# A change to a kernel

A Trainium2 kernel in Tile for eight cores. Each change is traced through the code before it is run; then its result is given, and at the end why.

## The inputs

From the reference program:

~~~python
kernel_name = 'mk_decoder_postln_d1_seqx_r4_56c701'
~~~

The reference program's inputs, by name, type and shape, before any split over the cores:

~~~text
x: bfloat16 [1, 2048, 256]
ctx_1024: bfloat16 [1, 1601, 256]
L0_attn_Wq: bfloat16 [64, 256]
L0_attn_Wk: bfloat16 [64, 256]
L0_attn_Wv: bfloat16 [64, 256]
L0_attn_Wo: bfloat16 [256, 64]
L0_xattn_Wq: bfloat16 [256, 1024]
L0_xattn_Wkv: bfloat16 [256, 2048]
L0_xattn_Wout: bfloat16 [1024, 256]
L0_xattn_bout: bfloat16 [256]
L0_ffn_w1_w: bfloat16 [1024, 256]
L0_ffn_w1_s: bfloat16 [1024]
L0_ffn_w2_w: bfloat16 [1024, 256]
L0_ffn_w2_s: bfloat16 [1024]
L0_ffn_h1_w: bfloat16 [1024, 1024]
L0_ffn_h1_s: bfloat16 [1024]
L0_ffn_h2_w: bfloat16 [1024, 1024]
L0_ffn_h2_s: bfloat16 [1024]
L0_ffn_w3_w: bfloat16 [256, 1024]
L0_ffn_w3_s: bfloat16 [256]
~~~

## The kernel

This version passes the check below.

~~~python
import numpy as np
import concourse.bass as bass
import concourse.tile as tile
from concourse import mybir
from concourse.expressions import smin
BF = mybir.dt.bfloat16
F32 = mybir.dt.float32
AF = mybir.ActivationFunctionType
OP = mybir.AluOpType
ET = mybir.EngineType
AX = ("core_a", "core_b", "hbm")
NCTX = 1601
D = 256
H = 1024
ROWS = 256
EXW = 72
def input_shard_spec():
    return {"x": (None, AX, None), "L0_xattn_Wkv": (AX, None)}
def _table():
    t = np.zeros((8, 16), np.float32)
    for r in range(8):
        t[r, 0:8] = np.arange(8) < r
        t[r, 8] = -float(256 * r - min(256 * r, NCTX - 256))
        t[r, 9] = float(NCTX - 256 * r)
    return t
def kernel(tc, ins, outs):
    nc = tc.nc
    out = outs[0]
    x, ctx = ins["x"], ins["ctx_1024"]
    wq, wk, wv, wo = (ins["L0_attn_W" + c] for c in "qkvo")
    xwkv, xwout, xbout = ins["L0_xattn_Wkv"], ins["L0_xattn_Wout"], ins["L0_xattn_bout"]
    w1, w2, h1, h2, w3 = (ins["L0_ffn_%s_w" % n] for n in ("w1", "w2", "h1", "h2", "w3"))
    s1, s2, sh1, sh2, s3 = (ins["L0_ffn_%s_s" % n] for n in ("w1", "w2", "h1", "h2", "w3"))
    table = nc.inline_tensor(_table(), name="rank_table")
    with (
        tc.sbuf_pool(name="sb", bufs=1) as sb,
        tc.psum_pool(name="ps", bufs=1) as pp,
        tc.manual_schedule(engines={ET.PE, ET.Activation, ET.DVE, ET.Pool, ET.SP}),
    ):
        def bank(i, name, dt=F32):
            return pp.tile([128, 512 if dt == F32 else 1024], dt, name=name, tag="b%d" % i, bufs=1)
        def T(shape, dt, name, **kw):
            return sb.tile(shape, dt, name=name, **kw)
        def transpose(dst, src, n=128):
            nc.tensor.transpose(dst, src, ident[:, 0:n])
        dif = T([128, 2, ROWS], F32, "dif")
        nc.gpsimd.iota(dif[:], pattern=[[-128, 2], [1, ROWS]], base=0, channel_multiplier=-1,
                       allow_small_or_imprecise_dtypes=True)
        xo = T([128, 2, D], BF, "xo")
        nc.sync.dma_start(out=xo[:], in_=x[0].rearrange("(j p) d -> p j d", p=128))
        wn = T([128, 3, D], BF, "wn")
        for i, w in enumerate((wk, wv, wq)):
            nc.sync.dma_start(out=wn[0:64, i, :], in_=w[:, :])
        xwv = T([128, H], BF, "xwv")
        nc.sync.dma_start(out=xwv[0:32, :], in_=xwkv[:, H : 2 * H])
        xwo = T([128, 8, D], BF, "xwo")
        nc.sync.dma_start(out=xwo[:], in_=xwout[:, :].rearrange("(b p) d -> p b d", p=128))
        won = T([128, 2, 128], BF, "won")
        nc.sync.dma_start(out=won[:, :, 0:64], in_=wo[:, :].rearrange("(j p) k -> p j k", p=128))
        bo = T([128, D], BF, "bo")
        nc.gpsimd.memset(bo[:], 0.0)
        nc.sync.dma_start(out=bo[0:1, :], in_=xbout[None, :])
        scn = T([128, 128], BF, "scn")
        nc.gpsimd.memset(scn[:], 0.0)
        for i, s in enumerate((s1, s2, sh1, sh2)):
            nc.sync.dma_start(out=scn[8 * i : 8 * i + 8, :], in_=s.rearrange("(b p) -> b p", p=128))
        s3b = T([128, D], BF, "s3b")
        nc.sync.dma_start(out=s3b[:], in_=s3[None, :].to_broadcast([128, D]))
        zt = T([128, 512], BF, "zt")
        nc.vector.memset(zt[:], 0.0)
        eps = T([128, 1], F32, "eps")
        nc.vector.memset(eps[:], 1e-5)
        junk = T([128, 1], F32, "junk")
        nc.scalar.activation(junk[:], eps[:], AF.Exp)
        pid = nc.scalar.partition_id()
        tab = T([128, 16], F32, "tab")
        nc.scalar.dma_start(out=tab[:], in_=table[bass.ds(pid, 1), :].to_broadcast([128, 16]))
        ctxa = T([128, 2, D], BF, "ctxa")
        nc.scalar.dma_start(out=ctxa[:], in_=ctx[0, bass.ds(smin(pid * 256, NCTX - 256), 256), :].rearrange(
            "(j p) d -> p j d", p=128))
        nc.vector.memset(wn[64:128], 0.0)
        ident = T([128, 128], BF, "ident")
        nc.vector.tensor_scalar(ident[:], dif[:, 0, 0:128], 0.0, None, op0=OP.is_equal)
        kf = T([128, 2, 128], BF, "kf")
        nc.vector.memset(kf[:, :, 64:128], 0.0)
        vo = T([128, 2, 65], BF, "vo")
        nc.vector.memset(vo[:, :, 64:65], 1.0)
        nc.vector.memset(xwv[32:64, :], 0.0)
        nc.gpsimd.memset(xwv[64:128, :], 0.0)
        imask = T([128, 8, 128], BF, "imask")
        nc.vector.memset(imask[:], 0.0)
        c128 = T([128, 128], BF, "c128")
        nc.vector.memset(c128[:], 1.0 / 128)
        ones = T([128, 256], BF, "ones")
        nc.vector.memset(ones[:], 1.0)
        nc.vector.memset(won[:, :, 64:128], 0.0)
        xwvT = T([128, 384], BF, "xwvT")
        nc.vector.memset(xwvT[:, 256:384], 0.0)
        woT = T([65, D + 1], BF, "woT")
        nc.vector.memset(woT[:], 0.0)
        nc.vector.memset(woT[64:65, D : D + 1], 1.0)
        cmask = T([128, 384], BF, "cmask")
        ex = T([128, 8, EXW], BF, "ex")
        M = T([128, 2, D], BF, "M")
        every = [T([128, 8, D], BF, "every%d" % j) for j in range(2)]
        pw = bank(7, "pw")
        def warm(n, cols=128):
            for _ in range(n):
                nc.tensor.matmul(pw[:, 0:cols], zt[:, 0:128], zt[:, 0:cols], start=True, stop=True)
        with tc.collective(
            replica_groups=[list(range(8))], shared_outs=[ex[:], M[:]], sems=2
        ) as cc:
            warm(4, 512)
            xoT = T([128, 2, ROWS], BF, "xoT")
            wT = T([128, 3, 2, 64], BF, "wT")
            px_ = [bank(k, "px_%d" % k, BF) for k in range(2)]
            for k in range(2):
                for j in range(2):
                    transpose(px_[k][:, j * 128 : j * 128 + 128], xo[:, j, k * 128 : k * 128 + 128])
            pwT = [bank(2 + i, "pwT%d" % i, BF) for i in range(3)]
            for i in range(2):
                for k in range(2):
                    transpose(pwT[i][:, k * 64 : k * 64 + 64], wn[:, i, k * 128 : k * 128 + 128], 64)
            nc.vector.tensor_copy(xoT[:, 0, :], px_[0][:, 0:256])
            nc.scalar.copy(wT[:, 0].rearrange("p k c -> p (k c)"), pwT[0][:, 0:128])
            nc.scalar.copy(xoT[:, 1, :], px_[1][:, 0:256])
            nc.vector.tensor_copy(wT[:, 1].rearrange("p k c -> p (k c)"), pwT[1][:, 0:128])
            for k in range(2):
                transpose(pwT[2][:, k * 64 : k * 64 + 64], wn[:, 2, k * 128 : k * 128 + 128], 64)
            warm(2)
            pk, pv = bank(5, "pk"), bank(6, "pv")
            for j in range(2):
                o = pk[:, j * 64 : j * 64 + 64]
                nc.tensor.matmul(o, c128[:], ones[:, 0:64], start=True, stop=False)
                for k in range(2):
                    nc.tensor.matmul(o, xoT[:, k, j * 128 : j * 128 + 128], wT[:, 0, k, :],
                                     start=False, stop=(k == 1))
            for j in range(2):
                for k in range(2):
                    nc.tensor.matmul(pv[:, j * 64 : j * 64 + 64], xoT[:, k, j * 128 : j * 128 + 128],
                                     wT[:, 1, k, :], start=(k == 0), stop=(k == 1))
            negone = T([128, 1], F32, "negone")
            nc.gpsimd.memset(negone[:], -1.0)
            ke = T([128, 128], F32, "ke")
            nc.scalar.activation(ke[:], pk[:, 0:128], AF.Exp, bias=negone[:])
            nc.scalar.copy(wT[:, 2].rearrange("p k c -> p (k c)"), pwT[2][:, 0:128])
            rm = T([128, 2], BF, "rm")
            nc.vector.tensor_copy(vo[:, :, 0:64], pv[:, 0:128].rearrange("p (j c) -> p j c", j=2))
            nc.vector.tensor_scalar(rm[:], dif[:, :, 0], tab[:, 8:9], None, op0=OP.is_le)
            nc.vector.scalar_tensor_tensor(kf[:, :, 0:64], ke[:].rearrange("p (j c) -> p j c", j=2), 1.0,
                                           pk[:, 0:128].rearrange("p (j c) -> p j c", j=2),
                                           op0=OP.min, op1=OP.max)
            pq = bank(0, "pq")
            for k in range(2):
                nc.tensor.matmul(pq[0:64, 0:256], wT[:, 2, k, :], xoT[:, k, :], start=(k == 0), stop=False)
            nc.tensor.matmul(pq[0:64, 0:256], c128[:, 0:64], ones[:], start=False, stop=True)
            cperm = ctxa[:].rearrange("p j (c b) -> p j b c", b=2)
            psum_c = bank(1, "psum_c")
            for b in range(2):
                for j in range(2):
                    nc.tensor.matmul(psum_c[:, b : b + 1], cperm[:, j, b], rm[:, j : j + 1],
                                     start=(j == 0), stop=(j == 1))
            pS = bank(2, "pS")
            for j in range(2):
                nc.tensor.matmul(pS[:, 0:65], kf[:, j, :], vo[:, j, :], start=(j == 0), stop=(j == 1))
            pay = T([128, EXW], BF, "pay")
            nc.vector.memset(pay[:], 0.0)
            nc.vector.tensor_copy(pay[:, 66:68], psum_c[:, 0:2])
            nc.vector.tensor_copy(pay[:, 0:65], pS[:, 0:65])
            nc.gpsimd.tensor_tensor(imask[:, :, 0:64], ident[:, 0:64].unsqueeze(1).to_broadcast([128, 8, 64]),
                                    tab[:, 0:8].unsqueeze(2).to_broadcast([128, 8, 64]), op=OP.mult)
            cc.remote_dma_broadcast_einops(ex[:], pay[:], remote_sem=cc.sems[0], repeat="R p f -> S p R f")
            cc.wait_inc(cc.sems[0], 16, acquire=[ex[:]])
            pxw = bank(3, "pxw", BF)
            for ib in range(8):
                transpose(pxw[:, ib * 32 : ib * 32 + 32], xwv[:, ib * 128 : ib * 128 + 128], 32)
            nc.scalar.copy(xwvT[:, 0:256], pxw[:, 0:256])
            qT = T([128, ROWS], BF, "qT")
            nc.gpsimd.memset(qT[:], 0.0)
            qe = T([64, 256], F32, "qe")
            nc.scalar.activation(qe[:], pq[0:64, 0:256], AF.Exp, bias=negone[0:64])
            nc.scalar.activation(junk[:], eps[:], AF.Sqrt)
            pkT = bank(4, "pkT", BF)
            for j in range(2):
                transpose(pkT[:, j * 128 : j * 128 + 128], kf[:, j, :])
            kT = T([128, ROWS], BF, "kT")
            nc.vector.tensor_copy(kT[:], pkT[:, 0:256])
            nc.vector.scalar_tensor_tensor(qT[0:64, :], qe[:], 1.0, pq[0:64, 0:256], op0=OP.min, op1=OP.max)
            nc.vector.tensor_scalar(cmask[:, 0:256], dif[:, 0, 0:256], 0.0, None, op0=OP.is_ge)
            nc.vector.tensor_scalar(cmask[:, 256:384], dif[:, 0, 0:128], 0.0, None, op0=OP.is_ge)
            pw_ = bank(6, "pw_", BF)
            for j in range(2):
                transpose(pw_[:, j * 128 : j * 128 + 128], won[:, j, :])
            pa = bank(5, "pa")
            nc.tensor.matmul(pa[:, 0:256], kT[:, 0:128], qT[:], start=True, stop=True)
            nc.tensor.matmul(pa[:, 256:384], kT[:, 128:256], qT[:, 128:256], start=True, stop=True)
            aT = T([128, 384], BF, "aT")
            nc.vector.tensor_tensor(aT[:], pa[:, 0:384], cmask[:], op=OP.mult)
            nc.vector.tensor_copy(woT[0:64, 0:D], pw_[0:64, 0:D])
            sel = T([128, 2, ROWS], BF, "sel")
            nc.gpsimd.tensor_scalar(sel[:], dif[:], tab[:, 8:9], None, op0=OP.is_equal)
            pM = bank(3, "pM")
            for ib in range(8):
                nc.tensor.matmul(pM[:, 0:256], xwvT[:, ib * 32 : ib * 32 + 128], xwo[:, ib, :],
                                 start=(ib == 0), stop=(ib == 7))
            mine = T([32, D], BF, "mine")
            nc.scalar.copy(mine[:], pM[0:32, 0:256])
            cc.remote_dma_broadcast_einops(M[:], mine[:], remote_sem=cc.sems[1],
                                           repeat="R (q b) d -> S (R q) b d", sizes={"b": 2})
            cc.wait_inc(cc.sems[1], 16, acquire=[M[:]])
        w1T = T([128, 2, H], BF, "w1T")
        w2T = T([128, 2, H], BF, "w2T")
        h1T = T([128, 8, H], BF, "h1T")
        h2T = T([128, 8, H], BF, "h2T")
        w3T = T([128, 8, D], BF, "w3T")
        for c in range(2):
            sl = slice(c * 512, (c + 1) * 512)
            for w, wT_ in ((w1, w1T), (w2, w2T)):
                nc.sync.dma_start_transpose(out=wT_[:, :, sl], in_=w[sl, :])
        for w, wT_ in ((h1, h1T), (h2, h2T)):
            for c in range(2):
                sl = slice(c * 512, (c + 1) * 512)
                nc.sync.dma_start_transpose(out=wT_[:, :, sl], in_=w[sl, :])
        nc.sync.dma_start_transpose(out=w3T[:], in_=w3[:, :])
        pc = bank(2, "pc")
        for b in range(2):
            for j in range(2):
                nc.tensor.matmul(pc[:, b * 256 : b * 256 + 256], cperm[:, j, b], sel[:, j, :],
                                 start=(j == 0), stop=(j == 1))
        csel = T([128, 2, ROWS], F32, "csel")
        nc.scalar.copy(csel[:], pc[:, 0:512].rearrange("p (b s) -> p b s", b=2))
        thr = T([128, 1], F32, "thr")
        nc.gpsimd.tensor_tensor(thr[:], tab[:, 9:10], dif[:, 0, 0:1], op=OP.add)
        mmean = T([128, ROWS], F32, "mmean")
        nc.gpsimd.tensor_scalar(mmean[:], dif[:, 0, :], thr[:], 1.0 / NCTX, op0=OP.is_ge, op1=OP.mult)
        pP = bank(4, "pP")
        for r in range(8):
            nc.tensor.matmul(pP[:, 0:65], imask[:, r, :], ex[:, r, 0:65], start=(r == 0), stop=(r == 7))
        S = T([128, 65], BF, "S")
        nc.vector.tensor_copy(S[:], pP[:, 0:65])
        meanT = T([128, 2], F32, "meanT")
        nc.vector.tensor_reduce(meanT[:], ex[:, :, 66:68].rearrange("p r c -> p c r"),
                                axis=mybir.AxisListType.X, op=OP.add)
        ctxT = T([128, 2, ROWS], BF, "ctxT")
        cm = T([128, 2, ROWS], F32, "cm")
        for b in range(2):
            nc.gpsimd.tensor_scalar(cm[:, b, :], mmean[:], meanT[:, b : b + 1], None, op0=OP.mult)
        nc.gpsimd.tensor_tensor(ctxT[:], cm[:], csel[:], op=OP.add)
        pn = bank(0, "pn")
        nc.tensor.matmul(pn[0:65, 0:256], vo[:, 0, :], aT[:, 0:256], start=True, stop=False)
        nc.tensor.matmul(pn[0:65, 128:256], vo[:, 1, :], aT[:, 256:384], start=False, stop=False)
        nc.tensor.matmul(pn[0:65, 0:256], S[:], qT[:], start=False, stop=True)
        nT = T([65, 256], BF, "nT")
        po = [bank(5 + j, "po%d" % j) for j in range(2)]
        for j in range(2):
            js = slice(j * 128, j * 128 + 128)
            nc.scalar.copy(nT[:, js], pn[0:65, js])
            nc.tensor.matmul(po[j][:, 0 : D + 1], nT[:, js], woT[:], start=True, stop=True)
        psc = bank(4, "psc", BF)
        transpose(psc[:, 0:32], scn[:], 32)
        sc = T([128, 32], F32, "sc")
        px = [bank(3, "px0"), bank(1, "px1")]
        for j in range(2):
            nc.tensor.matmul(px[j][:, 0:256], ones[:, 0:128], bo[:], start=True, stop=False)
            for b in range(2):
                nc.tensor.matmul(px[j][:, 0:256], ctxT[:, b, j * 128 : j * 128 + 128], M[:, b, :],
                                 start=False, stop=(b == 1))
        x1 = [T([128, D], F32, "x1_%d" % j) for j in range(2)]
        z = [T([128, D], BF, "z%d" % j) for j in range(2)]
        x2 = T([128, 2, D], BF, "x2")
        x2T = T([128, 2, ROWS], BF, "x2T")
        den, e1, rs = ([T([128, 1], F32, "%s%d" % (n, j)) for j in range(2)] for n in ("den", "e1", "rs"))
        mv = {}
        def stats(src, tag, bias, r):
            st = T([128, 6], F32, tag + "st")
            mv[tag] = T([128, 2], F32, tag + "mv")
            nc.vector.bn_stats(st[:], src)
            nc.vector.bn_aggr(mv[tag][:], st[:])
            nc.scalar.activation(r[:], mv[tag][:, 1:2], AF.Sqrt, bias=bias)
        def a1(j):
            nc.vector.tensor_scalar(den[j][:], po[j][:, D : D + 1], 1e-6, None, op0=OP.add)
            nc.vector.scalar_tensor_tensor(x1[j][:], xo[:, j, :], den[j][:], po[j][:, 0:D], op0=OP.mult, op1=OP.add)
            nc.vector.scalar_tensor_tensor(e1[j][:], den[j][:], 1e-5, den[j][:], op0=OP.mult, op1=OP.mult)
            stats(x1[j][:], "a%d" % j, e1[j][:], rs[j])
        def a2(j):
            nc.vector.reciprocal(rs[j][:], rs[j][:])
            nc.vector.scalar_tensor_tensor(z[j][:], x1[j][:], rs[j][:], px[j][:, 0:256], op0=OP.mult, op1=OP.add)
            stats(z[j][:], "b%d" % j, eps[:], rs[j])
        def a3(j):
            nc.vector.reciprocal(rs[j][:], rs[j][:])
            nc.vector.tensor_scalar(x2[:, j, :], z[j][:], mv["b%d" % j][:, 0:1], rs[j][:],
                                    op0=OP.subtract, op1=OP.mult)
            js = slice(j * 128, j * 128 + 128)
            pt = [bank((0, 5)[j] + k * 2, "pt%d%d" % (j, k), BF) for k in range(2)]
            for k in range(2):
                transpose(pt[k][:, 0:128], x2[:, j, k * 128 : k * 128 + 128])
            nc.scalar.copy(x2T[:, 0, js], pt[0][:, 0:128])
            nc.vector.tensor_copy(x2T[:, 1, js], pt[1][:, 0:128])
        a1(0)
        a1(1)
        nc.vector.tensor_copy(sc[:], psc[:, 0:32])
        warm(6, 512)
        a2(0)
        a2(1)
        a3(0)
        rot = [3]
        def nb():
            rot[0] = (rot[0] + 1) % 7
            return rot[0]
        ha = T([128, 8, ROWS], BF, "ha")
        hb = T([128, 8, ROWS], BF, "hb")
        hc = T([128, 8, ROWS], BF, "hc")
        def glu(hf):
            s = slice(hf * 128, hf * 128 + 128)
            for o in range(8):
                pg = bank(nb(), "pg")
                for i, wT in enumerate((w1T, w2T)):
                    for k in range(2):
                        nc.tensor.matmul(pg[:, i * 128 : i * 128 + 128], wT[:, k, o * 128 : o * 128 + 128],
                                         x2T[:, k, s], start=(k == 0), stop=(k == 1))
                sg = T([128, 128], F32, "sg", tag="sg", bufs=3)
                nc.scalar.activation(sg[:], pg[:, 0:128], AF.Silu, scale=sc[:, o : o + 1])
                nc.vector.scalar_tensor_tensor(ha[:, o, s], pg[:, 128:256], sc[:, 8 + o : 9 + o], sg[:],
                                               op0=OP.mult, op1=OP.mult)
        def hidden(wT, src, dst, so, s):
            n = s.stop - s.start
            for o in range(8):
                ph = bank(nb(), "ph")
                for k in range(8):
                    nc.tensor.matmul(ph[:, 0:n], wT[:, k, o * 128 : o * 128 + 128], src[:, k, s],
                                     start=(k == 0), stop=(k == 7))
                nc.scalar.activation(dst[:, o, s], ph[:, 0:n], AF.Gelu, scale=sc[:, so + o : so + o + 1])
        def last(cc, j):
            py = bank(nb(), "py")
            for k in range(8):
                nc.tensor.matmul(py[:, 0:256], hc[:, k, j * 128 : j * 128 + 128], w3T[:, k, :],
                                 start=(k == 0), stop=(k == 7))
            x3 = T([128, D], F32, "x3", tag="x3", bufs=2)
            r3 = T([128, 1], F32, "r3%d" % j)
            nc.vector.tensor_tensor(x3[:], py[:, 0:256], x2[:, j, :], op=OP.add)
            stats(x3[:], "c%d" % j, eps[:], r3)
            nc.vector.reciprocal(r3[:], r3[:])
            y = T([128, D], BF, "y%d" % j)
            nc.vector.tensor_scalar(y[:], x3[:], mv["c%d" % j][:, 0:1], r3[:], op0=OP.subtract, op1=OP.mult)
            cc.remote_dma_broadcast_einops(every[j][:], y[:], remote_sem=cc.sems[j],
                                           repeat="R p f -> S p R f")
            cc.wait_inc(cc.sems[j], 16, acquire=[every[j][:]])
            nc.sync.dma_start(out=out[0].rearrange("(r j p) d -> j p r d", r=8, p=128)[j], in_=every[j][:])
        glu(0)
        a3(1)
        glu(1)
        hidden(h1T, ha, hb, 16, slice(0, 256))
        nc.vector.tensor_tensor(w3T[:], w3T[:], s3b[:].unsqueeze(1).to_broadcast([128, 8, D]), op=OP.mult)
        with tc.collective(
            replica_groups=[list(range(8))], shared_outs=[every[0][:], every[1][:]], sems=2
        ) as cc:
            hidden(h2T, hb, hc, 24, slice(0, 128))
            last(cc, 0)
            hidden(h2T, hb, hc, 24, slice(128, 256))
            last(cc, 1)
~~~

## The check

Each version is built for the chip and then run in the instruction-level simulator with its race detector on. The run must end, and the outputs must be finite and agree with the reference within bounds. A version can fail by a data race, a semaphore race, a deadlock, NaN or inf, wrong values, a read of memory that it has not written, or a refusal by the build. The simulator fills memory that was never written with NaN and refuses most reads of bytes that still belong to an earlier tile. Tile gives a tile its slot at its first write; tiles of one tag take their slots in the order in which the code first writes them, while other ready work may be reordered; a deadlock over slots is found when the kernel is built.

## Change 1, to the kernel above

~~~diff
--- before.py
+++ after.py
@@ -13,7 +13,6 @@
 D = 256
 H = 1024
 ROWS = 256
-EXW = 72
 def input_shard_spec():
     return {"x": (None, AX, None), "L0_xattn_Wkv": (AX, None)}
 def _table():
@@ -54,14 +53,16 @@
         xwv = T([128, H], BF, "xwv")
         nc.sync.dma_start(out=xwv[0:32, :], in_=xwkv[:, H : 2 * H])
         xwo = T([128, 8, D], BF, "xwo")
-        nc.sync.dma_start(out=xwo[:], in_=xwout[:, :].rearrange("(b p) d -> p b d", p=128))
+        for q in range(4):
+            nc.gpsimd.dma_start(out=xwo[:, 2 * q : 2 * q + 2, :],
+                                in_=xwout[q * 256 : q * 256 + 256, :].rearrange("(b p) d -> p b d", p=128))
         won = T([128, 2, 128], BF, "won")
         nc.sync.dma_start(out=won[:, :, 0:64], in_=wo[:, :].rearrange("(j p) k -> p j k", p=128))
         bo = T([128, D], BF, "bo")
-        nc.gpsimd.memset(bo[:], 0.0)
+        nc.vector.memset(bo[:], 0.0)
         nc.sync.dma_start(out=bo[0:1, :], in_=xbout[None, :])
         scn = T([128, 128], BF, "scn")
-        nc.gpsimd.memset(scn[:], 0.0)
+        nc.vector.memset(scn[:], 0.0)
         for i, s in enumerate((s1, s2, sh1, sh2)):
             nc.sync.dma_start(out=scn[8 * i : 8 * i + 8, :], in_=s.rearrange("(b p) -> b p", p=128))
         s3b = T([128, D], BF, "s3b")
@@ -85,22 +86,23 @@
         nc.vector.memset(kf[:, :, 64:128], 0.0)
         vo = T([128, 2, 65], BF, "vo")
         nc.vector.memset(vo[:, :, 64:65], 1.0)
-        nc.vector.memset(xwv[32:64, :], 0.0)
-        nc.gpsimd.memset(xwv[64:128, :], 0.0)
-        imask = T([128, 8, 128], BF, "imask")
-        nc.vector.memset(imask[:], 0.0)
         c128 = T([128, 128], BF, "c128")
         nc.vector.memset(c128[:], 1.0 / 128)
-        ones = T([128, 256], BF, "ones")
+        ones = T([128, 128], BF, "ones")
         nc.vector.memset(ones[:], 1.0)
+        nc.vector.memset(xwv[32:64, :], 0.0)
         nc.vector.memset(won[:, :, 64:128], 0.0)
         xwvT = T([128, 384], BF, "xwvT")
         nc.vector.memset(xwvT[:, 256:384], 0.0)
+        qT = T([128, ROWS], BF, "qT")
+        nc.vector.memset(qT[64:128, :], 0.0)
+        ex = T([128, 8, 65], BF, "ex")
+        nc.vector.memset(ex[64:128, :, :], 0.0)
+        nc.gpsimd.memset(xwv[64:128, :], 0.0)
+        imask = T([128, 8, 128], BF, "imask")
         woT = T([65, D + 1], BF, "woT")
-        nc.vector.memset(woT[:], 0.0)
-        nc.vector.memset(woT[64:65, D : D + 1], 1.0)
-        cmask = T([128, 384], BF, "cmask")
-        ex = T([128, 8, EXW], BF, "ex")
+        tri = T([128, 128], BF, "tri")
+        exc = T([128, 8, 2], BF, "exc")
         M = T([128, 2, D], BF, "M")
         every = [T([128, 8, D], BF, "every%d" % j) for j in range(2)]
         pw = bank(7, "pw")
@@ -108,7 +110,7 @@
             for _ in range(n):
                 nc.tensor.matmul(pw[:, 0:cols], zt[:, 0:128], zt[:, 0:cols], start=True, stop=True)
         with tc.collective(
-            replica_groups=[list(range(8))], shared_outs=[ex[:], M[:]], sems=2
+            replica_groups=[list(range(8))], shared_outs=[ex[:], exc[:], M[:]], sems=3
         ) as cc:
             warm(4, 512)
             xoT = T([128, 2, ROWS], BF, "xoT")
@@ -125,9 +127,7 @@
             nc.scalar.copy(wT[:, 0].rearrange("p k c -> p (k c)"), pwT[0][:, 0:128])
             nc.scalar.copy(xoT[:, 1, :], px_[1][:, 0:256])
             nc.vector.tensor_copy(wT[:, 1].rearrange("p k c -> p (k c)"), pwT[1][:, 0:128])
-            for k in range(2):
-                transpose(pwT[2][:, k * 64 : k * 64 + 64], wn[:, 2, k * 128 : k * 128 + 128], 64)
-            warm(2)
+            warm(3)
             pk, pv = bank(5, "pk"), bank(6, "pv")
             for j in range(2):
                 o = pk[:, j * 64 : j * 64 + 64]
@@ -139,75 +139,82 @@
                 for k in range(2):
                     nc.tensor.matmul(pv[:, j * 64 : j * 64 + 64], xoT[:, k, j * 128 : j * 128 + 128],
                                      wT[:, 1, k, :], start=(k == 0), stop=(k == 1))
-            negone = T([128, 1], F32, "negone")
-            nc.gpsimd.memset(negone[:], -1.0)
+            for k in range(2):
+                transpose(pwT[2][:, k * 64 : k * 64 + 64], wn[:, 2, k * 128 : k * 128 + 128], 64)
             ke = T([128, 128], F32, "ke")
-            nc.scalar.activation(ke[:], pk[:, 0:128], AF.Exp, bias=negone[:])
+            nc.scalar.activation(ke[:], pk[:, 0:128], AF.Exp, bias=-1.0)
             nc.scalar.copy(wT[:, 2].rearrange("p k c -> p (k c)"), pwT[2][:, 0:128])
-            rm = T([128, 2], BF, "rm")
+            nc.vector.memset(imask[:], 0.0)
             nc.vector.tensor_copy(vo[:, :, 0:64], pv[:, 0:128].rearrange("p (j c) -> p j c", j=2))
-            nc.vector.tensor_scalar(rm[:], dif[:, :, 0], tab[:, 8:9], None, op0=OP.is_le)
             nc.vector.scalar_tensor_tensor(kf[:, :, 0:64], ke[:].rearrange("p (j c) -> p j c", j=2), 1.0,
                                            pk[:, 0:128].rearrange("p (j c) -> p j c", j=2),
                                            op0=OP.min, op1=OP.max)
-            pq = bank(0, "pq")
-            for k in range(2):
-                nc.tensor.matmul(pq[0:64, 0:256], wT[:, 2, k, :], xoT[:, k, :], start=(k == 0), stop=False)
-            nc.tensor.matmul(pq[0:64, 0:256], c128[:, 0:64], ones[:], start=False, stop=True)
+            warm(2)
+            pq = [bank(j, "pq%d" % j) for j in range(2)]
+            for j in range(2):
+                o = pq[j][0:64, 0:128]
+                nc.tensor.matmul(o, c128[:, 0:64], ones[:], start=True, stop=False)
+                for k in range(2):
+                    nc.tensor.matmul(o, wT[:, 2, k, :], xoT[:, k, j * 128 : j * 128 + 128],
+                                     start=False, stop=(k == 1))
+            pS = bank(2, "pS")
+            for j in range(2):
+                nc.tensor.matmul(pS[:, 0:65], kf[:, j, :], vo[:, j, :], start=(j == 0), stop=(j == 1))
+            pay = T([64, 65], BF, "pay")
+            nc.vector.tensor_copy(pay[:], pS[0:64, 0:65])
+            nc.gpsimd.tensor_tensor(imask[:, :, 0:64], ident[:, 0:64].unsqueeze(1).to_broadcast([128, 8, 64]),
+                                    tab[:, 0:8].unsqueeze(2).to_broadcast([128, 8, 64]), op=OP.mult)
+            cc.remote_dma_broadcast_einops(ex[0:64], pay[:], remote_sem=cc.sems[0], repeat="R p f -> S p R f")
+            cc.wait_inc(cc.sems[0], 16, acquire=[ex[:]])
+            qe = [T([64, 128], F32, "qe%d" % j) for j in range(2)]
+            for j in range(2):
+                nc.scalar.activation(qe[j][:], pq[j][0:64, 0:128], AF.Exp, bias=-1.0)
+            pkT = bank(4, "pkT", BF)
+            for j in range(2):
+                transpose(pkT[:, j * 128 : j * 128 + 128], kf[:, j, :])
+            kT = T([128, ROWS], BF, "kT")
+            nc.scalar.copy(kT[:], pkT[:, 0:256])
+            nc.scalar.activation(junk[:], eps[:], AF.Sqrt)
+            for j in range(2):
+                nc.vector.scalar_tensor_tensor(qT[0:64, j * 128 : j * 128 + 128], qe[j][:], 1.0,
+                                               pq[j][0:64, 0:128], op0=OP.min, op1=OP.max)
+            rm = T([128, 2], BF, "rm")
+            nc.vector.tensor_scalar(rm[:], dif[:, :, 0], tab[:, 8:9], None, op0=OP.is_le)
+            nc.vector.tensor_scalar(tri[:], dif[:, 0, 0:128], 0.0, None, op0=OP.is_ge)
+            pxw = bank(3, "pxw", BF)
+            for ib in range(8):
+                transpose(pxw[:, ib * 32 : ib * 32 + 32], xwv[:, ib * 128 : ib * 128 + 128], 32)
+            nc.vector.tensor_copy(xwvT[:, 0:256], pxw[:, 0:256])
             cperm = ctxa[:].rearrange("p j (c b) -> p j b c", b=2)
-            psum_c = bank(1, "psum_c")
+            psum_c = bank(6, "psum_c")
             for b in range(2):
                 for j in range(2):
                     nc.tensor.matmul(psum_c[:, b : b + 1], cperm[:, j, b], rm[:, j : j + 1],
                                      start=(j == 0), stop=(j == 1))
-            pS = bank(2, "pS")
-            for j in range(2):
-                nc.tensor.matmul(pS[:, 0:65], kf[:, j, :], vo[:, j, :], start=(j == 0), stop=(j == 1))
-            pay = T([128, EXW], BF, "pay")
-            nc.vector.memset(pay[:], 0.0)
-            nc.vector.tensor_copy(pay[:, 66:68], psum_c[:, 0:2])
-            nc.vector.tensor_copy(pay[:, 0:65], pS[:, 0:65])
-            nc.gpsimd.tensor_tensor(imask[:, :, 0:64], ident[:, 0:64].unsqueeze(1).to_broadcast([128, 8, 64]),
-                                    tab[:, 0:8].unsqueeze(2).to_broadcast([128, 8, 64]), op=OP.mult)
-            cc.remote_dma_broadcast_einops(ex[:], pay[:], remote_sem=cc.sems[0], repeat="R p f -> S p R f")
-            cc.wait_inc(cc.sems[0], 16, acquire=[ex[:]])
-            pxw = bank(3, "pxw", BF)
-            for ib in range(8):
-                transpose(pxw[:, ib * 32 : ib * 32 + 32], xwv[:, ib * 128 : ib * 128 + 128], 32)
-            nc.scalar.copy(xwvT[:, 0:256], pxw[:, 0:256])
-            qT = T([128, ROWS], BF, "qT")
-            nc.gpsimd.memset(qT[:], 0.0)
-            qe = T([64, 256], F32, "qe")
-            nc.scalar.activation(qe[:], pq[0:64, 0:256], AF.Exp, bias=negone[0:64])
-            nc.scalar.activation(junk[:], eps[:], AF.Sqrt)
-            pkT = bank(4, "pkT", BF)
-            for j in range(2):
-                transpose(pkT[:, j * 128 : j * 128 + 128], kf[:, j, :])
-            kT = T([128, ROWS], BF, "kT")
-            nc.vector.tensor_copy(kT[:], pkT[:, 0:256])
-            nc.vector.scalar_tensor_tensor(qT[0:64, :], qe[:], 1.0, pq[0:64, 0:256], op0=OP.min, op1=OP.max)
-            nc.vector.tensor_scalar(cmask[:, 0:256], dif[:, 0, 0:256], 0.0, None, op0=OP.is_ge)
-            nc.vector.tensor_scalar(cmask[:, 256:384], dif[:, 0, 0:128], 0.0, None, op0=OP.is_ge)
-            pw_ = bank(6, "pw_", BF)
-            for j in range(2):
-                transpose(pw_[:, j * 128 : j * 128 + 128], won[:, j, :])
-            pa = bank(5, "pa")
-            nc.tensor.matmul(pa[:, 0:256], kT[:, 0:128], qT[:], start=True, stop=True)
-            nc.tensor.matmul(pa[:, 256:384], kT[:, 128:256], qT[:, 128:256], start=True, stop=True)
-            aT = T([128, 384], BF, "aT")
-            nc.vector.tensor_tensor(aT[:], pa[:, 0:384], cmask[:], op=OP.mult)
-            nc.vector.tensor_copy(woT[0:64, 0:D], pw_[0:64, 0:D])
-            sel = T([128, 2, ROWS], BF, "sel")
-            nc.gpsimd.tensor_scalar(sel[:], dif[:], tab[:, 8:9], None, op0=OP.is_equal)
-            pM = bank(3, "pM")
+            payc = T([128, 2], BF, "payc")
+            nc.vector.tensor_copy(payc[:], psum_c[:, 0:2])
+            cc.remote_dma_broadcast_einops(exc[:], payc[:], remote_sem=cc.sems[1], repeat="R p f -> S p R f")
+            cc.wait_inc(cc.sems[1], 16, acquire=[exc[:]])
+            pa0, pa1 = bank(5, "pa0"), bank(0, "pa1")
+            aT = T([128, 3, 128], BF, "aT")
+            nc.tensor.matmul(pa0[:, 0:128], kT[:, 0:128], qT[:, 0:128], start=True, stop=True)
+            nc.vector.tensor_tensor(aT[:, 0, :], pa0[:, 0:128], tri[:], op=OP.mult)
+            nc.tensor.matmul(pa1[:, 0:128], kT[:, 0:128], qT[:, 128:256], start=True, stop=True)
+            nc.tensor.matmul(pa1[:, 128:256], kT[:, 128:256], qT[:, 128:256], start=True, stop=True)
+            pM = bank(1, "pM")
             for ib in range(8):
                 nc.tensor.matmul(pM[:, 0:256], xwvT[:, ib * 32 : ib * 32 + 128], xwo[:, ib, :],
                                  start=(ib == 0), stop=(ib == 7))
+            pP = bank(4, "pP")
+            for r in range(8):
+                nc.tensor.matmul(pP[:, 0:65], imask[:, r, :], ex[:, r, :], start=(r == 0), stop=(r == 7))
+            S = T([128, 65], BF, "S")
+            nc.vector.tensor_copy(S[:], pP[:, 0:65])
             mine = T([32, D], BF, "mine")
             nc.scalar.copy(mine[:], pM[0:32, 0:256])
-            cc.remote_dma_broadcast_einops(M[:], mine[:], remote_sem=cc.sems[1],
+            cc.remote_dma_broadcast_einops(M[:], mine[:], remote_sem=cc.sems[2],
                                            repeat="R (q b) d -> S (R q) b d", sizes={"b": 2})
-            cc.wait_inc(cc.sems[1], 16, acquire=[M[:]])
+            cc.wait_inc(cc.sems[2], 16, acquire=[M[:]])
         w1T = T([128, 2, H], BF, "w1T")
         w2T = T([128, 2, H], BF, "w2T")
         h1T = T([128, 8, H], BF, "h1T")
@@ -222,87 +229,110 @@
                 sl = slice(c * 512, (c + 1) * 512)
                 nc.sync.dma_start_transpose(out=wT_[:, :, sl], in_=w[sl, :])
         nc.sync.dma_start_transpose(out=w3T[:], in_=w3[:, :])
-        pc = bank(2, "pc")
+        nc.vector.tensor_copy(aT[:, 1, :], pa1[:, 0:128])
+        nc.vector.tensor_tensor(aT[:, 2, :], pa1[:, 128:256], tri[:], op=OP.mult)
+        pwo = bank(5, "pwo", BF)
+        for j in range(2):
+            transpose(pwo[:, j * 128 : j * 128 + 128], won[:, j, :])
+        nc.vector.memset(woT[:], 0.0)
+        nc.vector.memset(woT[64:65, D : D + 1], 1.0)
+        nc.vector.tensor_copy(woT[0:64, 0:D], pwo[0:64, 0:D])
+        pn = [bank((2, 3)[j], "pn%d" % j) for j in range(2)]
+        nc.tensor.matmul(pn[0][0:65, 0:128], vo[:, 0, :], aT[:, 0, :], start=True, stop=False)
+        nc.tensor.matmul(pn[0][0:65, 0:128], S[:], qT[:, 0:128], start=False, stop=True)
+        nc.tensor.matmul(pn[1][0:65, 0:128], S[:], qT[:, 128:256], start=True, stop=False)
+        for t in range(2):
+            nc.tensor.matmul(pn[1][0:65, 0:128], vo[:, t, :], aT[:, 1 + t, :], start=False, stop=(t == 1))
+        nT = [T([65, 128], BF, "nT%d" % j) for j in range(2)]
+        po = [bank((6, 0)[j], "po%d" % j) for j in range(2)]
+        for j in range(2):
+            nc.scalar.copy(nT[j][:], pn[j][0:65, 0:128])
+            nc.tensor.matmul(po[j][:, 0 : D + 1], nT[j][:], woT[:], start=True, stop=True)
+        sel = T([128, 2, ROWS], BF, "sel")
+        nc.vector.tensor_scalar(sel[:], dif[:], tab[:, 8:9], None, op0=OP.is_equal)
+        pc = bank(4, "pc")
         for b in range(2):
             for j in range(2):
                 nc.tensor.matmul(pc[:, b * 256 : b * 256 + 256], cperm[:, j, b], sel[:, j, :],
                                  start=(j == 0), stop=(j == 1))
-        csel = T([128, 2, ROWS], F32, "csel")
-        nc.scalar.copy(csel[:], pc[:, 0:512].rearrange("p (b s) -> p b s", b=2))
+        ctxT = T([128, 2, 2, ROWS], BF, "ctxT")
+        nc.scalar.copy(ctxT[:, 0], pc[:, 0:512].rearrange("p (b s) -> p b s", b=2))
         thr = T([128, 1], F32, "thr")
         nc.gpsimd.tensor_tensor(thr[:], tab[:, 9:10], dif[:, 0, 0:1], op=OP.add)
-        mmean = T([128, ROWS], F32, "mmean")
-        nc.gpsimd.tensor_scalar(mmean[:], dif[:, 0, :], thr[:], 1.0 / NCTX, op0=OP.is_ge, op1=OP.mult)
-        pP = bank(4, "pP")
-        for r in range(8):
-            nc.tensor.matmul(pP[:, 0:65], imask[:, r, :], ex[:, r, 0:65], start=(r == 0), stop=(r == 7))
-        S = T([128, 65], BF, "S")
-        nc.vector.tensor_copy(S[:], pP[:, 0:65])
+        late = T([128, ROWS], BF, "late")
+        nc.gpsimd.tensor_scalar(late[:], dif[:, 0, :], thr[:], None, op0=OP.is_ge)
         meanT = T([128, 2], F32, "meanT")
-        nc.vector.tensor_reduce(meanT[:], ex[:, :, 66:68].rearrange("p r c -> p c r"),
-                                axis=mybir.AxisListType.X, op=OP.add)
-        ctxT = T([128, 2, ROWS], BF, "ctxT")
-        cm = T([128, 2, ROWS], F32, "cm")
-        for b in range(2):
-            nc.gpsimd.tensor_scalar(cm[:, b, :], mmean[:], meanT[:, b : b + 1], None, op0=OP.mult)
-        nc.gpsimd.tensor_tensor(ctxT[:], cm[:], csel[:], op=OP.add)
-        pn = bank(0, "pn")
-        nc.tensor.matmul(pn[0:65, 0:256], vo[:, 0, :], aT[:, 0:256], start=True, stop=False)
-        nc.tensor.matmul(pn[0:65, 128:256], vo[:, 1, :], aT[:, 256:384], start=False, stop=False)
-        nc.tensor.matmul(pn[0:65, 0:256], S[:], qT[:], start=False, stop=True)
-        nT = T([65, 256], BF, "nT")
-        po = [bank(5 + j, "po%d" % j) for j in range(2)]
-        for j in range(2):
-            js = slice(j * 128, j * 128 + 128)
-            nc.scalar.copy(nT[:, js], pn[0:65, js])
-            nc.tensor.matmul(po[j][:, 0 : D + 1], nT[:, js], woT[:], start=True, stop=True)
-        psc = bank(4, "psc", BF)
-        transpose(psc[:, 0:32], scn[:], 32)
-        sc = T([128, 32], F32, "sc")
-        px = [bank(3, "px0"), bank(1, "px1")]
-        for j in range(2):
-            nc.tensor.matmul(px[j][:, 0:256], ones[:, 0:128], bo[:], start=True, stop=False)
-            for b in range(2):
-                nc.tensor.matmul(px[j][:, 0:256], ctxT[:, b, j * 128 : j * 128 + 128], M[:, b, :],
-                                 start=False, stop=(b == 1))
+        nc.vector.tensor_reduce(meanT[:], exc[:].rearrange("p r c -> p c r"), axis=mybir.AxisListType.X, op=OP.add)
+        def mean_rows(b):
+            nc.vector.tensor_scalar(ctxT[:, 1, b, :], late[:], meanT[:, b : b + 1], 1.0 / NCTX,
+                                    op0=OP.mult, op1=OP.mult)
         x1 = [T([128, D], F32, "x1_%d" % j) for j in range(2)]
         z = [T([128, D], BF, "z%d" % j) for j in range(2)]
         x2 = T([128, 2, D], BF, "x2")
         x2T = T([128, 2, ROWS], BF, "x2T")
-        den, e1, rs = ([T([128, 1], F32, "%s%d" % (n, j)) for j in range(2)] for n in ("den", "e1", "rs"))
+        den, e1, rs, ve = ([T([128, 1], F32, "%s%d" % (n, j)) for j in range(2)] for n in ("den", "e1", "rs", "ve"))
+        mhalf = T([128, 1], F32, "mhalf")
+        nc.gpsimd.memset(mhalf[:], -0.5)
         mv = {}
-        def stats(src, tag, bias, r):
+        def bn(src, tag):
             st = T([128, 6], F32, tag + "st")
             mv[tag] = T([128, 2], F32, tag + "mv")
             nc.vector.bn_stats(st[:], src)
             nc.vector.bn_aggr(mv[tag][:], st[:])
-            nc.scalar.activation(r[:], mv[tag][:, 1:2], AF.Sqrt, bias=bias)
-        def a1(j):
+            return mv[tag][:, 1:2]
+        def rsqrt_pool(dst, tmp, var, add):
+            nc.vector.tensor_tensor(tmp[:], var, add, op=OP.add)
+            nc.gpsimd.tensor_tensor(dst[:], tmp[:], mhalf[:], op=OP.pow)
+        def den_(j):
             nc.vector.tensor_scalar(den[j][:], po[j][:, D : D + 1], 1e-6, None, op0=OP.add)
+        def x1_(j):
             nc.vector.scalar_tensor_tensor(x1[j][:], xo[:, j, :], den[j][:], po[j][:, 0:D], op0=OP.mult, op1=OP.add)
+        def e1_(j):
             nc.vector.scalar_tensor_tensor(e1[j][:], den[j][:], 1e-5, den[j][:], op0=OP.mult, op1=OP.mult)
-            stats(x1[j][:], "a%d" % j, e1[j][:], rs[j])
-        def a2(j):
-            nc.vector.reciprocal(rs[j][:], rs[j][:])
+        def z_(j):
             nc.vector.scalar_tensor_tensor(z[j][:], x1[j][:], rs[j][:], px[j][:, 0:256], op0=OP.mult, op1=OP.add)
-            stats(z[j][:], "b%d" % j, eps[:], rs[j])
-        def a3(j):
-            nc.vector.reciprocal(rs[j][:], rs[j][:])
+        def x2_(j):
             nc.vector.tensor_scalar(x2[:, j, :], z[j][:], mv["b%d" % j][:, 0:1], rs[j][:],
                                     op0=OP.subtract, op1=OP.mult)
+        def x2T_(j, b, act):
             js = slice(j * 128, j * 128 + 128)
-            pt = [bank((0, 5)[j] + k * 2, "pt%d%d" % (j, k), BF) for k in range(2)]
+            pt = [bank(b[k], "pt%d%d" % (j, k), BF) for k in range(2)]
             for k in range(2):
                 transpose(pt[k][:, 0:128], x2[:, j, k * 128 : k * 128 + 128])
-            nc.scalar.copy(x2T[:, 0, js], pt[0][:, 0:128])
+            (nc.scalar.copy if act else nc.vector.tensor_copy)(x2T[:, 0, js], pt[0][:, 0:128])
             nc.vector.tensor_copy(x2T[:, 1, js], pt[1][:, 0:128])
-        a1(0)
-        a1(1)
+        psc = bank(2, "psc", BF)
+        transpose(psc[:, 0:32], scn[:], 32)
+        sc = T([128, 32], F32, "sc")
+        px = [bank(5, "px0"), bank(1, "px1")]
+        den_(0)
+        x1_(0)
+        e1_(0)
+        va = bn(x1[0][:], "a0")
+        nc.scalar.activation(rs[0][:], va, AF.Sqrt, bias=e1[0][:])
+        nc.scalar.activation(junk[:], eps[:], AF.Silu)
+        mean_rows(0)
+        mean_rows(1)
+        for j in range(2):
+            nc.tensor.matmul(px[j][:, 0:256], ones[:], bo[:], start=True, stop=False)
+            for h in range(2):
+                for b in range(2):
+                    nc.tensor.matmul(px[j][:, 0:256], ctxT[:, h, b, j * 128 : j * 128 + 128], M[:, b, :],
+                                     start=False, stop=(h == 1 and b == 1))
+        warm(4, 512)
+        nc.vector.reciprocal(rs[0][:], rs[0][:])
+        den_(1)
+        z_(0)
+        x1_(1)
+        vb = bn(z[0][:], "b0")
+        rsqrt_pool(rs[0], ve[0], vb, eps[:])
+        e1_(1)
+        rsqrt_pool(rs[1], ve[1], bn(x1[1][:], "a1"), e1[1][:])
         nc.vector.tensor_copy(sc[:], psc[:, 0:32])
-        warm(6, 512)
-        a2(0)
-        a2(1)
-        a3(0)
+        x2_(0)
+        x2T_(0, (6, 2), True)
+        z_(1)
+        rsqrt_pool(rs[1], ve[1], bn(z[1][:], "b1"), eps[:])
         rot = [3]
         def nb():
             rot[0] = (rot[0] + 1) % 7
@@ -310,17 +340,17 @@
         ha = T([128, 8, ROWS], BF, "ha")
         hb = T([128, 8, ROWS], BF, "hb")
         hc = T([128, 8, ROWS], BF, "hc")
-        def glu(hf):
-            s = slice(hf * 128, hf * 128 + 128)
-            for o in range(8):
+        def glu(os, s):
+            n = s.stop - s.start
+            for o in os:
                 pg = bank(nb(), "pg")
-                for i, wT in enumerate((w1T, w2T)):
+                for i, wT_ in enumerate((w1T, w2T)):
                     for k in range(2):
-                        nc.tensor.matmul(pg[:, i * 128 : i * 128 + 128], wT[:, k, o * 128 : o * 128 + 128],
+                        nc.tensor.matmul(pg[:, i * n : i * n + n], wT_[:, k, o * 128 : o * 128 + 128],
                                          x2T[:, k, s], start=(k == 0), stop=(k == 1))
-                sg = T([128, 128], F32, "sg", tag="sg", bufs=3)
-                nc.scalar.activation(sg[:], pg[:, 0:128], AF.Silu, scale=sc[:, o : o + 1])
-                nc.vector.scalar_tensor_tensor(ha[:, o, s], pg[:, 128:256], sc[:, 8 + o : 9 + o], sg[:],
+                sg = T([128, 256], F32, "sg", tag="sg", bufs=3)
+                nc.scalar.activation(sg[:, 0:n], pg[:, 0:n], AF.Silu, scale=sc[:, o : o + 1])
+                nc.vector.scalar_tensor_tensor(ha[:, o, s], pg[:, n : 2 * n], sc[:, 8 + o : 9 + o], sg[:, 0:n],
                                                op0=OP.mult, op1=OP.mult)
         def hidden(wT, src, dst, so, s):
             n = s.stop - s.start
@@ -336,19 +366,21 @@
                 nc.tensor.matmul(py[:, 0:256], hc[:, k, j * 128 : j * 128 + 128], w3T[:, k, :],
                                  start=(k == 0), stop=(k == 7))
             x3 = T([128, D], F32, "x3", tag="x3", bufs=2)
-            r3 = T([128, 1], F32, "r3%d" % j)
+            r3, v3 = T([128, 1], F32, "r3%d" % j), T([128, 1], F32, "v3%d" % j)
             nc.vector.tensor_tensor(x3[:], py[:, 0:256], x2[:, j, :], op=OP.add)
-            stats(x3[:], "c%d" % j, eps[:], r3)
-            nc.vector.reciprocal(r3[:], r3[:])
+            rsqrt_pool(r3, v3, bn(x3[:], "c%d" % j), eps[:])
             y = T([128, D], BF, "y%d" % j)
             nc.vector.tensor_scalar(y[:], x3[:], mv["c%d" % j][:, 0:1], r3[:], op0=OP.subtract, op1=OP.mult)
             cc.remote_dma_broadcast_einops(every[j][:], y[:], remote_sem=cc.sems[j],
                                            repeat="R p f -> S p R f")
             cc.wait_inc(cc.sems[j], 16, acquire=[every[j][:]])
             nc.sync.dma_start(out=out[0].rearrange("(r j p) d -> j p r d", r=8, p=128)[j], in_=every[j][:])
-        glu(0)
-        a3(1)
-        glu(1)
+        half = [slice(0, 128), slice(128, 256)]
+        glu(range(4), half[0])
+        x2_(1)
+        x2T_(1, (4, 5), False)
+        glu(range(4, 8), slice(0, 256))
+        glu(range(4), half[1])
         hidden(h1T, ha, hb, 16, slice(0, 256))
         nc.vector.tensor_tensor(w3T[:], w3T[:], s3b[:].unsqueeze(1).to_broadcast([128, 8, D]), op=OP.mult)
         with tc.collective(
~~~

### Trace

1. Hunks in diff order.
 - `EXW` is removed, and `xwo` is loaded by four `nc.gpsimd.dma_start` pieces.
 - The `bo` and `scn` memsets move to DVE.
 - `ones` shrinks to [128,128]. `qT[64:128]` and `ex[64:128]` are zeroed early, and the `imask` and `woT` memsets move later.
 - `tri` replaces `cmask`, `exc` is new, and `sems=3`.
 - `pwT[2]` transposes move, and `bias=-1.0` replaces `negone`.
 - `pq` splits over banks 0 and 1. `pay` becomes [64,65] into `ex[0:64]`, and `payc` goes into `exc`.
 - `pa0`/`pa1` use banks 5/0, `pM` 1, `pP` 4, `psum_c` 6. `aT` becomes [128,3,128].
 - After the collective: `pwo` 5, `pn` 2/3, `po` 6/0, `pc` 4, `psc` 2, `px` 5/1. `ctxT` gains a dimension, with `late` and `mean_rows` new.
 - `rsqrt_pool` uses `OP.pow` on Pool. The row-tile chain is interleaved, and `glu` takes an `os` range and slice `s`.

2. `xwo` pieces: q=0 fills blocks 0:2 from rows 0:256, q=1 blocks 2:4, and q=3 blocks 6:8 from rows 768:1024. All eight are written before `pM`. These are plain bf16 copies, which Pool may issue. The DVE memsets of `bo` and `scn` precede their SP loads in the code and have no upstream wait, so SP can only be delayed. That closes the hunk.

3. Is `ones[:]` still wide enough? `pk` takes `ones[:, 0:64]`, `pq` has 128-column outputs, and `px` uses it as a [128,128] stationary operand. All fit. For `pq`, 128 rows of 1/128 times 1 add 1.0, so exp((q+1)-1), then min with 1 and max with q+1, gives the same feature map.

4. Who writes all of `ex`? `nc.vector.memset(ex[64:128, :, :], 0.0)` writes the upper half before the collective. The peers write `ex[0:64]`, eight blocks of 65 columns. The halves share no byte, so the memset and remote writes do not race. `pP` reads `ex[:, r, :]` over 128 partitions after `wait_inc(cc.sems[0], 16, acquire=[ex[:]])`. `imask` is memset whole on DVE, then Pool fills columns 0:64, whose rows 64:128 are zero through `ident`. Thus rows 64:128 of `S` are zero and finite.

5. `qT`: rows 64:128 come from the early memset; rows 0:64 from two DVE ops, columns 0:128 and 128:256. Both precede `pa0` and `pa1` in the code. `kT` rows 64:128 are zero through the zeroed columns of `kf`.

6. Semaphores: `ex` uses `sems[0]`, `exc` uses `sems[1]`, `M` uses `sems[2]`, each with one broadcast and one wait of 16. The same count of 16 served payloads of [128,72] and [32,256], so it does not follow the payload's shape. No semaphore has two producers' rounds. Could waits form a ring? Every core sends `ex` from local data only, then `exc` from `ctxa` and `rm`, local too. `mine` comes from `xwv` and `xwo`. Even though `pP`'s wait on `ex` precedes the `M` send in the code, no core's `ex` send needs a peer's `ex`, `exc` or `M` data, so the ring does not form.

7. Banks inside the collective, each against the old tile's last read:
 - b0: `px_0` copied to `xoT`, `pq0` read by `qe[0]` and the DVE op, then `pa1`.
 - b1: `px_1`, `pq1`, then `pM`.
 - b2: `pwT0`, `pS`. b3: `pwT1`, `pxw`.
 - b4: `pwT2` read by ACT, `pkT` read by ACT, `pP`.
 - b5: `pk`, `pa0`. b6: `pv`, `psum_c`.

 Every last read stands earlier in the code than the next first write.

8. Banks after it: `pwo` b5 follows the `pa0` multiply. `pn` b2 and b3 follow the `pay` and `xwvT` copies. `po` b6 follows `payc`, and b0 follows both `pa1` reads. `pc` b4 follows `S`. `psc` b2 follows the `nT[0]` copy. `px` b5 follows `woT`, b1 follows `mine`. `x2T_(0, (6, 2), True)` needs `po[0]` read by `den_(0)` and `x1_(0)`, and `psc` read by `sc`; both appear above it. No wait points forward.

9. `nb()` from `rot=[3]`: the first `glu` takes 4,5,6,0, old tiles `pc`, `px0`, `pt00`, `po1`. Their reads (`ctxT`, `z_(0)`, the `x2T` copy, `x1_(1)`) precede. `x2T_(1, (4, 5), False)` follows both readers of those `pg` tiles. The wide `glu` takes 1,2,3,4, and `z_(1)` has read `px1`. With n=256, `pg[:, 256:512]` ends exactly at 512 fp32, one bank. The final `glu` takes 5,6,0,1.

10. Two groups share a `pg` bank, each opening with `start`. The Trainium skill's PSUM page says the second `first_mm` clears bits across the bank but leaves data. Group i=0 is complete before i=1 starts, so nothing is lost. In `pn[1]` the opener is the `S` matmul with `start=True`, then t=0 and t=1 with `stop` at t=1.

11. Coverage of `ha`: o 0..3 columns 0:128, then o 4..7 columns 0:256, then o 0..3 columns 128:256. `x2T` columns 128:256 are written before the wide loop. `hidden(h1T, ...)` reads only complete data.

12. Causality: block 0 is masked by `tri` (query minus key at least 0). Keys of tile 0 against queries of tile 1 have a difference of at least 1, so the plain copy is right. Block 2 takes `tri` again. This equals the old `cmask`.

13. `ctxT[:, 0]` holds selected bf16 context rows, `ctxT[:, 1]` the mean on late rows. `px` sums h and b, four matmuls plus bias. Summing in PSUM replaces the earlier fp32 add; rounding stays at bf16 level.

14. Norm chain: `rs[0]` is sqrt then reciprocal for a0, read by `z_(0)`, then rewritten by Pool for b0 before `x2_(0)`. `rs[1]` follows a1, `z_(1)`, b1, `x2_(1)`. `mhalf` is memset before the first pow. Variance plus a positive term raised to -0.5 is the reciprocal root, finite. Cross-engine edges are tile dependencies that the framework tracks.

15. Operand rules: Pool never names PSUM; `tmp`, `mhalf`, `late`, `thr` are all SBUF. Two-input DVE ops in SBUF start at partition 0. The ScalarE page states that bias may be an immediate, which supports `bias=-1.0`. On `OP.pow` in a Pool `tensor_tensor` the Trainium skill does not say; the printed lines show same-shape fp32 [128,1] operands.

16. No fault is established. The riskiest new access is the full-partition read of `ex`, closed by the early `memset(ex[64:128, :, :], 0.0)` with the acquire. Remaining doubt lies with builder acceptance of the immediate bias and the Pool pow. The forecast is a pass.

Verdict before the run: it passes the check (chance of passing: 75 in 100).

### Result

The version passed the check.

## Why change 1 passed

A near version read memory that it had not written, or went out of bounds:

~~~text
concourse.bass_interp.WorkerFailure: Worker process crashed during simulation: 1 (exit code 1), 2 (exit code 1), 3 (exit code 1), 4 (exit code 1), 5 (exit code 1), 6 (exit code 1), 7 (exit code 1), 8 (exit code 1)
Worker 1 raised RuntimeError: Attempt to read data for sbuf tensor ctxT_346 (id: 55) accessed memory that's uninitialized
(The other workers' errors are in this exception's `raised`, and on stderr.)
~~~

From that version to this one:

~~~diff
--- before.py
+++ after.py
@@ -306,11 +306,4 @@
         sc = T([128, 32], F32, "sc")
         px = [bank(5, "px0"), bank(1, "px1")]
-        for j in range(2):
-            nc.tensor.matmul(px[j][:, 0:256], ones[:], bo[:], start=True, stop=False)
-            for h in range(2):
-                for b in range(2):
-                    nc.tensor.matmul(px[j][:, 0:256], ctxT[:, h, b, j * 128 : j * 128 + 128], M[:, b, :],
-                                     start=False, stop=(h == 1 and b == 1))
-        warm(4, 512)
         den_(0)
         x1_(0)
@@ -321,4 +314,11 @@
         mean_rows(0)
         mean_rows(1)
+        for j in range(2):
+            nc.tensor.matmul(px[j][:, 0:256], ones[:], bo[:], start=True, stop=False)
+            for h in range(2):
+                for b in range(2):
+                    nc.tensor.matmul(px[j][:, 0:256], ctxT[:, h, b, j * 128 : j * 128 + 128], M[:, b, :],
+                                     start=False, stop=(h == 1 and b == 1))
+        warm(4, 512)
         nc.vector.reciprocal(rs[0][:], rs[0][:])
         den_(1)
~~~

The place that breaks most easily is the second half of `ctxT`. The change widens it to `[128, 2, 2, ROWS]`: `nc.scalar.copy(ctxT[:, 0], ...)` fills half 0, and half 1 has one writer only, `mean_rows(b)`, a function that writes nothing until it is called. In the kernel before the change, one `nc.gpsimd.tensor_tensor(ctxT[:], ...)` filled the whole tile ahead of the `px` matmuls.

The passing version calls `mean_rows(0)` and `mean_rows(1)` and only then issues the matmuls reading `ctxT[:, h, b, ...]`. Their inputs come earlier too: `late`, and `meanT` from `exc` after `acquire=[exc[:]]`.

The near version differs only in placing the `px` loop and `warm(4, 512)` before `den_(0)`, hence before both calls. The message says a read of `ctxT_346` "accessed memory that's uninitialized". It names no instruction; the read is likely the first `h = 1` matmul of `px0`, on `ctxT[:, 1, 0, 0:128]`.

The deciding rule is from the code and the message: a read depends only on writers already issued in the code, so a later writer cannot supply it, and here the simulator refuses the read of bytes never written. A chip run of the near version is not run.

The trace in hindsight. Step 13 came closest: it says `ctxT[:, 1]` holds "the mean on late rows", but never asks whether the `mean_rows` calls precede the `px` matmuls, the order on which the near version failed. Step 16 instead named the full read of `ex`, closed in step 4, as the riskiest new access. The guess in steps 15 and 16 about the immediate `bias=-1.0` and `OP.pow` on Pool is settled for the build and simulator only; the chip is not run.

To carry over. When a tile gains a half that is filled by a helper function, place the helper's calls, not its definition, against the first matmul that reads that half.
